# A change to a kernel

A Trainium2 kernel in raw Bass. Each change is traced through the code before it is run; then its result is given, and at the end why.

## The inputs

From the reference program:

~~~python
kernel_name = 'mk_xattn_ffn_d1_seqx_r8_f1d4cc'
~~~

The reference program's inputs, by name, type and shape:

~~~text
x: float32 [16, 64, 512]
ctx_4096: float32 [16, 64, 512]
fside_Bx32xSxS2_0: float32 [16, 32, 64, 64]
mask_BxSxS2_bk0: bool [16, 64, 64]
L0_xattn_Wq: float32 [512, 4096]
L0_xattn_Wk: float32 [512, 4096]
L0_xattn_Wv: float32 [512, 4096]
L0_xattn_Wo: float32 [4096, 512]
L0_ffn_base_W: float32 [512, 512]
L0_ffn_base_b: float32 [512]
L0_ffn_router_W: float32 [15, 512]
L0_ffn_router_b: float32 [15]
L0_ffn_A: float32 [8, 16, 512]
L0_ffn_B: float32 [8, 512, 16]
L0_ffn_expert_map: int32 [15]
~~~

## The kernel

This version passes the check below. Parts that the changes do not touch are left out, as marked.

~~~python
from contextlib import ExitStack
import concourse.bass as bass
from concourse import mybir
F32 = mybir.dt.float32
F32R = mybir.dt.float32r
U32 = mybir.dt.uint32
U8 = mybir.dt.uint8
I32 = mybir.dt.int32
ALU = mybir.AluOpType
ACT = mybir.ActivationFunctionType
AX = mybir.AxisListType
P = 128
B, S, D, H, DH = 16, 64, 512, 32, 128
T = B * S
NT = T // P
DC = D // P
# ... lines 17 to 36 left out
QB = QA + 1
# ... lines 38 to 65 left out
def xattn_ffn(nc, x, ctx_in, bias_in, mask_in, Wq, Wk, Wv, Wo, base_W, base_b, router_W, router_b,
# ... lines 67 to 69 left out
    out_d = out.rearrange("(a c) s d -> (c s) a d", c=2)
# ... lines 71 to 81 left out
    x_hbm = nc.dram_tensor("x_hbm", (NT, P, D), F32).ap()
    w_hbm = nc.dram_tensor("w_hbm", (NFW, P, D), F32).ap()
    p_hbm = nc.dram_tensor("p_hbm", (H, P, NB * S), F32).ap()
    with ExitStack() as stack:
# ... lines 86 to 95 left out
        wo = [[at(f"wo_{part}{i}", R0 + 32768 + 8192 * i + 4096 * n, [P, 2, D], F32R)
# ... lines 97 to 99 left out
        a_raw = at("a_raw", R0 + 18432, [P, D])
        r_raw = at("r_raw", R0 + 20480, [32, D])
        a_back, r_back, b_back = w_stage[1], w_stage[2], w_stage[0]
        bw_raw = at("bw_raw", R0 + 24576, [P, DC, D])
        r0 = R0 + 49152
        bb = at("bb", r0, [P, D])
# ... lines 106 to 129 left out
        fw = [at("fw_hi_", R1 + 32768, [P, DC, D], F32R), at("fw_lo_", R1 + 40960, [P, DC, D], F32R)]
# ... lines 131 to 134 left out
        bt = [at("bt_hi", R2 + 8192, [P, D], F32R), at("bt_lo", R2 + 10240, [P, D], F32R)]
        R3 = 129024
        ctx = at("ctx", R3, [P, NT, D])
        y = at("y", R3, [P, NT, D])
# ... lines 139 to 154 left out
        xn = at("xn", R5 + 4096, [P, 2, D])
# ... lines 156 to 158 left out
        wo_raw = at("wo_raw", R5 + 12288, [P, 2, D])
# ... lines 160 to 163 left out
        xn2 = at("xn2", R6, [P, NX, D])
        hwT_hi = at("hwT_hi", R6 + 8192, [P, 2, P], F32R)
        hwT_lo = at("hwT_lo", R6 + 8192 + 1024, [P, 2, P], F32R)
# ... lines 167 to 190 left out
        pF = [pY[0], pY[1], pP[0], pP[1]]
# ... lines 192 to 223 left out
        stored = sem("stored")
# ... lines 225 to 253 left out
        yb_made, f_full, out_made = sem("yb_made"), sem("f_full"), sem("out_made")
        block = stack.enter_context(nc.Block())
        def ffn_weight(n, part):
# ... lines 257 to 263 left out
            else:
                dst, src = bt[part][:, :].rearrange("p (c m) -> p c m", c=DC), b_back[:, :, :]
# ... lines 266 to 270 left out
        def raw_block(w, r, c):
            raw, width = raw_of(w)
            return raw[:, 2 * r:2 * r + 2, c * width:(c + 1) * width]
# ... lines 274 to 324 left out
        def _(sp):
# ... lines 326 to 428 left out
                    store(n - 1, 2, c21_made)
                if 17 <= n < 29 and n % 3 == 2:
                    x_back((n - 17) // 3)
                if n != Q0:
                    store(n, 3, c22_made)
                if n in (0, 4, 8):
                    load_wv(n // 4 + 1)
                if n == 6:
                    for t in range(NT):
                        sp.wait_ge(turned, 8)
                        sp.dma_start(y[:, t, :], x_d[:, t, :]).then_inc(ld_x[t], 16)
                if n == 7:
                    for f in range(2):
                        for i in range(2):
                            sp.dma_start(mask8[64 * f:64 * f + 64, i::2, :], mask_d[f, i]).then_inc(ld_mask, 16)
                if n in (9, 10):
                    sp.wait_ge(prod, DONE[0, 7])
                    load_wk(n - 5)
                if n == 20:
                    load_wo(0)
                if n in (28, 29):
                    sp.wait_ge(as_lo, 8)
                    load_bias(n - 28)
            load_wk(QA - 10)
            store(QA, 0, c11_made)
            sp.wait_ge(s_full, 2)
            load_k(1)
            for h in (2, 3):
                sp.wait_ge(s_read, h - 1)
                load_bias(h)
            store(QA, 3, c22_made)
            store(QA, 1, c12_made)
            sp.wait_ge(prod, DONE[QA, 4])
            load_v(0)
            store(QA, 2, c21_made)
            load_wk(QA - 9)
            sp.wait_ge(wo_l, 1)
            load_wo(1)
            for i in range(NP - 1):
                if i + 2 < NP:
                    sp.wait_ge(s_full, 2 * i + 4)
                    load_k(i + 2)
                    for s in range(2):
                        sp.wait_ge(s_read, 2 * i + 3 + s)
                        load_bias(2 * i + 4 + s)
                if i + 24 < NSET:
                    load_wk(i + 24)
                sp.wait_ge(o_full, 4 * (i + 1))
                if i == 0:
                    for n in range(4):
                        sp.wait_ge(put[0][n], 16 * (QA // 2 + 1))
                load_v(i + 1)
                h = 2 * i + 2
                if by_blocks(h):
                    store_p(h)
                    store_p(h + 1)
                    load_p(h)
                    load_p(h + 1)
                if i + 2 < NP:
                    sp.wait_ge(wo_l, i + 2)
                    load_wo(i + 2)
                if i == 1:
                    sp.dma_start(bw_raw[:, :, :], bw_d).then_inc(ld_ffn, 16)
                    sp.dma_start(rb[:, :], router_b.partition_broadcast(P)).then_inc(ld_small, 16)
                    sp.dma_start(mapi[:, :], emap.partition_broadcast(P)).then_inc(ld_small, 16)
                if 4 <= i < 8:
                    load_w(i - 4)
                if 3 <= i < 7:
                    store_w(i - 3)
                if 5 <= i < 9:
                    load_b(i - 5)
                if i == 7:
                    sp.dma_start(a_raw[:, :], a_d).then_inc(ld_a, 16)
                    sp.wait_ge(r_clear, 1)
                    sp.dma_start(r_raw[0:NR, :], router_W).then_inc(ld_a, 16)
                if 9 <= i < 12:
                    load_w(i - 5)
                if 8 <= i < 11:
                    store_w(i - 4)
                if i == 12:
# ... lines 509 to 517 stand in the diff
            pool.wait_ge(made0, 1)
            nc.gpsimd.affine_select(out=ident[:, :], in_=ident[:, :], compare_op=ALU.not_equal, fill=1.0,
                                    base=0, pattern=[[-1, P]], channel_multiplier=1).then_inc(made, 1)
            nc.gpsimd.memset(mhalf[:, :], -0.5).then_inc(made0, 1)
            pool.wait_ge(made0, 2)
            def rstd_of(n):
                pool.wait_ge(ve_made, n + 1)
                b = n % NX
                nc.gpsimd.tensor_tensor(rstd[:, b:b + 1], ve[:, b:b + 1], mhalf[:, :], ALU.pow).then_inc(rstd_made, 1)
            def sums_of_b(w):
                tw = tw_of(w)
                wait_raw(pool, w)
                if w == 4:
                    for slot in TW:
                        pool.wait_ge(w_lo[slot], 4)
                pool.wait_ge(w_lo[3], w)
                nc.gpsimd.tensor_tensor(tw[:, 0, :, :], raw_block(w, 1, 1), raw_block(w, 0, 1), ALU.subtract
                                        ).then_inc(tw_made, 1)
                pool.wait_ge(w_lo[2], w)
                pool.wait_ge(tw_made, 4 * w + 1)
                nc.gpsimd.tensor_tensor(tw[:, 1, :, :], tw[:, 0, :, :], raw_block(w, 0, 0), ALU.add
                                        ).then_inc(tw_made, 1)
                pool.wait_ge(w_lo[4], w)
                nc.gpsimd.tensor_tensor(tw[:, 2, :, :], raw_block(w, 0, 1), raw_block(w, 0, 0), ALU.subtract
                                        ).then_inc(tw_made, 1)
                pool.wait_ge(w_lo[6], w)
                pool.wait_ge(tw_made, 4 * w + 2)
                nc.gpsimd.tensor_tensor(tw[:, 3, :, :], raw_block(w, 1, 0), tw[:, 1, :, :], ALU.subtract
                                        ).then_inc(tw_made, 1)
            def add_mask(h):
                pool.wait_ge(ld_bias[h % 2], 64 * (h // 2 + 1))
                b = bias[h % 2]
                nc.gpsimd.tensor_tensor(b[:, :, :], b[:, :, :], madd[:, :, :], ALU.add).then_inc(bias_made, 1)
            for n in range(QA + 1):
                if n in (1, 5, 9):
                    sums_of_b(n // 4 + 1)
                if n >= NV - 1:
                    sums_of_b(wset(n + 1))
                if n == Q0 - 1:
                    pool.wait_ge(mask_made, 1)
                    add_mask(0)
                    add_mask(1)
                if 15 <= n < 27 and n % 3 == 0:
                    rstd_of((n - 15) // 3 * 2)
                    rstd_of((n - 15) // 3 * 2 + 1)
            for i in range(NP):
                if i + 22 < NSET:
                    sums_of_b(i + 22)
                if i + 1 < NP:
                    add_mask(2 * i + 2)
                    add_mask(2 * i + 3)
                if i == 6:
                    pool.wait_ge(put_w, 48)
                    nc.gpsimd.memset(r_raw[:, :], 0.0).then_inc(r_clear, 1)
            pool.wait_ge(ld_small, 48)
            for t in range(NT):
                b = t % NX
                if t >= NX:
                    pool.wait_ge(xn2_made, t - NX + 1)
                rstd_of(NT + t)
                pool.wait_ge(rstd_made, NT + t + 1)
                nc.gpsimd.tensor_scalar(shift[:, b:b + 1], mv[:, b, 0:1], rstd[:, b:b + 1], -1.0, ALU.mult,
                                        ALU.mult).then_inc(shift_made, 1)
        @block.scalar
        def _(act):
            act.wait_ge(made0, 2)
            nc.scalar.activation(warm[:, :], mhalf[:, :], ACT.Exp).then_inc(warmed, 1)
            def copy_p1(n):
                act.wait_ge(prod, DONE[n, 1])
                if n >= 2:
                    act.wait_ge(c11_made, n)
                nc.scalar.copy(c1_s[:, :], x_bank(n)[:, :]).then_inc(c1_made, 1)
            def copy_u(n):
                act.wait_ge(prod, DONE[n, 6])
                if n >= 2:
                    act.wait_ge(c21_made, n - 1)
                nc.scalar.copy(u_s[n % 2][:, :], x_bank(n)[:, :]).then_inc(u_made, 1)
            def copy_v(n):
                act.wait_ge(prod, DONE[n, 5])
                if n >= 1:
# ... lines 598 to 736 left out
            w2 = next_set(QB)
# ... lines 738 to 755 left out
            higher(w2, 0)
            copy_u(QB)
            exp(1, 1)
            higher(w2, 1)
            higher(w2, 2)
            copy_v(QB)
            higher(w2, 3)
            higher(w2, 4)
# ... lines 764 to 766 left out
            higher(w2, 5)
            higher(w2, 6)
# ... lines 769 to 835 left out
            for t in range(NT):
                act.wait_ge(hwT_full, t + 1)
                nc.scalar.copy(hwT_hi[:, t % 2, :], pTurn[t % 2][:, 0:P]).then_inc(hwT_h, 1)
        @block.vector
        def _(dve):
            def lower(dst, src, hi, done):
                nc.vector.tensor_tensor(dst, src, hi.bitcast(F32), ALU.subtract).then_inc(done, 1)
            def lower_w(w, slot):
                dve.wait_ge(w_hi[slot], w + 1)
                lower(w_part(w, 1)[:, slot, :, :], w_source(w, slot), w_part(w, 0)[:, slot, :, :], w_lo[slot])
            def make_c11(n):
# ... lines 847 to 849 left out
                nc.vector.tensor_tensor(piece(n, 0), y_bank(n)[:, :], c1_s[:, :], ALU.add).then_inc(c11_made, 1)
            def make_c22(n):
# ... lines 852 to 854 left out
                nc.vector.tensor_tensor(piece(n, 3), y_bank(n)[:, :], v_s[:, :], ALU.add).then_inc(c22_made, 1)
            def make_c21(n):
                dve.wait_ge(prod, DONE[n, 4])
                wait_piece(dve, n, 2)
                nc.vector.tensor_tensor(piece(n, 2), y_bank(n)[:, :], u_s[n % 2][:, :], ALU.add).then_inc(c21_made, 1)
# ... lines 860 to 867 left out
            def sums_of_a(j):
# ... lines 869 to 885 left out
                nc.vector.tensor_tensor(s1, rows_[:, 0:2], rows_[:, 2:4], ALU.add).then_inc(sum_step, 1)
# ... lines 887 to 903 left out
            def plus_eps(n):
                b = n % NX
                nc.vector.tensor_scalar(ve[:, b:b + 1], mv[:, b, 1:2], EPS, None, ALU.add
# ... lines 907 to 943 left out
            def first_t2():
                dve.wait_ge(tw_made, 1)
                nc.vector.tensor_tensor(twv[:, 1, :, :], twv[:, 0, :, :], raw_block(0, 0, 0), ALU.add
# ... lines 947 to 955 left out
            lower_w(0, 0)
            first_low(1)
            lower_w(0, 1)
# ... lines 959 to 966 left out
            lower_w(0, 5)
            sums_of_a(1)
            lower_w(0, 3)
            sums_low(1)
            lower_w(0, 2)
# ... lines 972 to 975 left out
            lower_w(0, 4)
# ... lines 977 to 979 left out
            lower_w(0, 6)
# ... lines 981 to 985 left out
            for n in range(3, QA):
# ... lines 987 to 989 left out
                if w is not None:
                    lower_w(w, 0)
                if late is not None:
                    lower_w(late, 5)
                if n >= NV:
                    make_c11(n)
                if w is not None:
                    lower_w(w, 1)
                make_c21(n - 1)
                if late is not None:
                    lower_w(late, 6)
                if j is not None:
                    sums_of_a(j)
                if w is not None:
                    lower_w(w, 2)
                    lower_w(w, 3)
# ... lines 1006 to 1012 left out
                if w is not None:
                    lower_w(w, 4)
                if n == 15:
                    dve.wait_ge(ld_mask, 64)
                    nc.vector.tensor_scalar(madd[:, :, :], mask8[:, :, :], -NEG, NEG, ALU.mult, ALU.add
# ... lines 1018 to 1036 left out
            def add_tile(pair, t):
# ... lines 1038 to 1040 left out
                nc.vector.tensor_tensor(y[:, t, :], y[:, t, :], y_bank_of(pair, t)[:, :], ALU.add).then_inc(y_added, 1)
            def biased(h):
# ... lines 1043 to 1048 left out
                nc.vector.scalar_tensor_tensor(out=pr[h % 2][:, :, :],
                                               in0=s_bank(h)[:, :].rearrange("p (b k) -> p b k", k=S),
                                               scalar=SCALE, in1=bias[h % 2][:, :, :], op0=ALU.mult,
                                               op1=ALU.add).then_inc(s_read, 1)
# ... lines 1053 to 1061 left out
                                        ALU.mult).then_inc(sm_step, 1)
            def invert_last(h):
                s = h % 2
                dve.wait_ge(exp_made, NB * (h + 1))
                nc.vector.reciprocal(rs[:, s, :], sm[:, s, :]).then_inc(sm_step, 1)
                dve.wait_ge(sm_step, 4 * last_pair + 3 + 2 * s)
                nc.vector.tensor_tensor(rs[:, s, :], rs[:, s, :], some[:, :], ALU.mult).then_inc(sm_step, 1)
            def turn_weights(m, dst, src):
                nc.vector.transpose(dst.rearrange("p g (c q) -> p c g q", c=DC),
                                    src.rearrange("p (c g q) -> p c g q", c=DC, g=4)).then_inc(wt_made, 1)
            def prepare_ffn(i):
                if 3 <= i < 7:
                    dve.wait_ge(ld_ffn, 16)
                    if i == 6:
                        dve.wait_ge(put_w, 16)
                    turn_weights(i - 3, w_stage[(i - 3) % 3][:, :, :], bw_raw[:, i - 3, :])
                elif i == 8:
                    dve.wait_ge(ld_a, 32)
                    dve.wait_ge(put_w, 64)
                    turn_weights(DC, w_stage[0][:, :, :], a_raw[:, :])
                elif i == 9:
                    dve.wait_ge(put_w, 80)
                    turn_weights(DC + 1, w_stage[0][0:32, :, :], r_raw[:, :])
                elif i == 10:
                    dve.wait_ge(put_w, 96)
                    dve.wait_ge(ld_ffn, 16 * (1 + DC))
                    turn_weights(DC + 2, w_stage[0][:, :, :], b_raw[:, :, :].rearrange("p o n -> p (o n)"))
            def weights(h):
                dve.wait_ge(sm_step, 4 * (h // 2) + 4 + (2 * (h % 2) if h // 2 == last_pair else 0))
                nc.vector.tensor_tensor(pr[h % 2][:, :, :], pr[h % 2][:, :, :],
                                        rs[:, h % 2, :].unsqueeze(2).to_broadcast([P, NB, S]),
                                        ALU.mult).then_inc(p_made, 1)
            def turn_blocks(h):
                dve.wait_ge(p_made, h + 1)
                if h >= 4:
                    dve.wait_ge(put_p[h % 2], 16 * (h // 2 - 1))
                nc.vector.transpose(pb[h % 2][:, :, :].rearrange("p a (j q) -> p j a q", q=32),
                                    pr[h % 2][:, :, :].rearrange("p (j a) (k q) -> p j (a k) q", a=2, q=32)
                                    ).then_inc(pb_made, 1)
            def o_low(h, n):
                s = h % 2
                dve.wait_ge(o_hi, 2 * h + n + 1)
                o = oT_of(h // 2)
                lower(of_parity(o[1], s, n), pO_of[s][n][:, :].rearrange("p (t q) -> p t q", q=S),
                      of_parity(o[0], s, n), o_lo)
            def lower_wo(i):
                dve.wait_ge(wo_h, i + 1)
                hi, lo = wo[i % 2]
                lower(lo[:, :, :], wo_raw[:, :, :], hi[:, :, :], wo_l)
            def lower_of(w, slot):
                if w is not None:
                    lower_w(w, slot)
            n, w, late = QA, next_set(QA), late_set(QA)
            w2 = next_set(QB)
            lower_w(w, 0)
            lower_w(late, 5)
            make_c11(n)
            lower_w(w, 1)
            make_c21(n - 1)
            lower_w(late, 6)
            lower_w(w, 2)
            lower_w(w, 3)
            biased(0)
            largest(0)
            biased(1)
            largest(1)
            make_c22(n)
            lower_w(w, 4)
            lower_w(w, 5)
            make_c21(n)
            lower_w(w, 6)
            make_c11(QB)
            lower_w(w2, 0)
            lower_w(w2, 1)
            lower_w(w2, 2)
            invert(0)
            weights(0)
            make_c22(QB)
            weights(1)
            lower_w(w2, 3)
# ... lines 1142 to 1149 stand in the diff
                h = 2 * i
                biased(h + 2)
                largest(h + 2)
                biased(h + 3)
                largest(h + 3)
                o_low(h, 0)
                if i == 0:
                    make_c11(n)
                o_low(h, 1)
                o_low(h + 1, 0)
# ... lines 1160 to 1165 stand in the diff
                    lower_of(w, 1)
                add_tile(i, 0)
                if i == 0:
                    lower_of(w, 1)
                invert(i + 1)
                add_tile(i, 1)
                weights(h + 2)
                turn_blocks(h + 2)
                if i == NP - 3:
                    make_c22(n)
                    add_tile(i, 2)
                    weights(h + 3)
                    turn_blocks(h + 3)
                    add_tile(i, 3)
                    make_c21(n)
                    add_tile(i, 4)
                    break
                add_tile(i, 2)
                weights(h + 3)
                turn_blocks(h + 3)
                add_tile(i, 3)
                lower_of(w, 2)
                make_c22(n)
                lower_of(w, 3)
# ... lines 1190 to 1201 stand in the diff
                    dve.wait_ge(msk, 2)
                    for e in range(E):
                        nc.vector.tensor_scalar(onehot[:, e, :], mapf[:, :], float(e), None, ALU.is_equal
                                                ).then_inc(sel_made, 1)
            i = NP - 2
            h = 2 * i
            biased(h + 2)
            largest(h + 2)
            biased(h + 3)
            largest(h + 3)
            lower_wo(i)
            o_low(h, 0)
            o_low(h, 1)
            add_tile(i - 1, 5)
            o_low(h + 1, 0)
            o_low(h + 1, 1)
            add_tile(i - 1, 6)
            add_tile(i - 1, 7)
            invert_last(h + 2)
            weights(h + 2)
            turn_blocks(h + 2)
            add_tile(i, 0)
            invert_last(h + 3)
            weights(h + 3)
            turn_blocks(h + 3)
            add_tile(i, 1)
            add_tile(i, 2)
            lower_wo(NP - 1)
            add_tile(i, 3)
            split_ffn(0)
            add_tile(i, 4)
            split_ffn(1)
            add_tile(i, 5)
            split_ffn(2)
            add_tile(i, 6)
            o_low(h + 2, 0)
            o_low(h + 2, 1)
            o_low(h + 3, 0)
            o_low(h + 3, 1)
            add_tile(i, 7)
            for part in range(3, NFW):
                split_ffn(part)
            dve.wait_ge(sel_made, E)
            for part in range(2):
                ins = nc.vector.memset(ar[part][:, :, ER + NR:GW].bitcast(U32), 0)
            ins.then_inc(sel_made, 1)
            def chain(ins, n):
                ins.then_inc(r_step, 1)
                dve.wait_ge(r_step, n + 1)
            def two(bank_):
                return bank_[:, :].rearrange("p (t n) -> p t n", t=2)
            def keep(k):
                n = k * RB
                tiles = slice(k * NRB, (k + 1) * NRB)
                dve.wait_ge(g_full, (k + 1) * NRB)
                for i in (2 * k, 2 * k + 1):
                    ins = nc.vector.tensor_tensor(lg[:, 2 * i:2 * i + 2, :], two(pG[i])[:, :, ER:ER + NR],
                                                  rb[:, :].unsqueeze(1).to_broadcast([P, 2, NR]), ALU.add)
                    chain(ins, n + i - 2 * k)
                chain(nc.vector.tensor_reduce(lmax[:, tiles], lg[:, tiles, :], AX.X, ALU.max), n + 2)
                nc.vector.tensor_tensor(lg[:, tiles, :], lg[:, tiles, :],
                                        lmax[:, tiles].unsqueeze(2).to_broadcast([P, NRB, NR]), ALU.subtract
                                        ).then_inc(lg_made, 1)
                dve.wait_ge(ex_made, k + 1)
                chain(nc.vector.tensor_reduce(esum[:, tiles], ex[:, tiles, :], AX.X, ALU.add), n + 3)
                for t in range(k * NRB, (k + 1) * NRB):
                    ins = nc.vector.max(top[:, t, :], ex[:, t, :])
                chain(ins, n + 4)
                nc.vector.reciprocal(rsum[:, tiles], esum[:, tiles]).then_inc(r_step, 1)
                for t in range(k * NRB, (k + 1) * NRB):
                    ins = nc.vector.match_replace(left[:, t, :], top[:, t, :], ex[:, t, :], -1.0)
                chain(ins, n + 6)
                chain(nc.vector.scalar_tensor_tensor(out=kept[:, tiles, :], in0=left[:, tiles, :], scalar=0.0,
                                                     in1=ex[:, tiles, :], op0=ALU.is_lt, op1=ALU.mult), n + 7)
            def weigh(k):
                n = k * RB
                tiles = slice(k * NRB, (k + 1) * NRB)
                chain(nc.vector.tensor_tensor(ew[:, :, :, :], onehot[:, :, :].unsqueeze(1).to_broadcast([P, NRB, E, NR]),
                                              kept[:, tiles, :].unsqueeze(2).to_broadcast([P, NRB, E, NR]),
                                              ALU.mult), n + 8)
                chain(nc.vector.tensor_reduce(we[:, tiles, :], ew[:, :, :, :], AX.X, ALU.add), n + 9)
                chain(nc.vector.tensor_tensor(wn[:, tiles, :], we[:, tiles, :],
                                              rsum[:, tiles].unsqueeze(2).to_broadcast([P, NRB, E]), ALU.mult), n + 10)
                for t in range(k * NRB, (k + 1) * NRB):
                    nc.vector.tensor_tensor(hw[:, t, :].rearrange("p (e r) -> p e r", e=E),
                                            two(pG[t // 2])[:, t % 2, 0:ER].rearrange("p (e r) -> p e r", e=E),
                                            wn[:, t, :].unsqueeze(2).to_broadcast([P, E, R]), ALU.mult
                                            ).then_inc(hw_made, 1)
            add_tile(last_pair, 0)
            for i in range(NT + 3):
                if i < NT:
                    dve.wait_ge(y_added, last_pair * NT + i + 1)
                    sums(NT + i, i)
                    if i + 1 < NT and i > 0:
                        add_tile(last_pair, i + 1)
                    if i >= NX:
                        dve.wait_ge(shift_made, i - NX + 1)
                    moments(NT + i)
                    add_eps(NT + i)
                    if i == 0:
                        add_tile(last_pair, 1)
                if i >= 3:
                    t = i - 3
                    dve.wait_ge(turned_hi, t + 1)
                    cols = slice(t * P, (t + 1) * P)
                    lower(xT_lo[:, :, cols], pTurn[t % 2][:, :].rearrange("p (c t) -> p c t", c=DC),
                          xT_hi[:, :, cols], turned_lo)
            def lower_hw(t):
                dve.wait_ge(hwT_h, t + 1)
                lower(hwT_lo[:, t % 2, :], pTurn[t % 2][:, 0:P], hwT_hi[:, t % 2, :], hwT_l)
            def plus_bb(t):
                nc.vector.tensor_tensor(y[:, t, :], y[:, t, :], bb[:, :], ALU.add).then_inc(yb_made, 1)
            keep(0)
            weigh(0)
            keep(1)
            lower_hw(0)
            lower_hw(1)
            weigh(1)
            dve.wait_ge(xn2_made, NT)
            plus_bb(0)
            for t in range(NT):
                if t + 1 < NT:
# ... lines 1324 to 1330 stand in the diff
        def _(pe):
            def product(bank_, pairs, first=True, last=True, read_between=False):
                terms = [(a[i], b[j]) for a, b in pairs for i, j in ((0, 0), (1, 0), (0, 1))]
                for n, (a, b) in enumerate(terms):
                    mm = nc.tensor.matmul(bank_, a, b, start=first and n == 0, stop=last and n == len(terms) - 1,
                                          skip_group_check=read_between)
                return mm
            def of_slots(j, slot, w):
                cols, hi, lo = tile_cols(j), w_part(w, 0), w_part(w, 1)
                return [((co_hi[:, slot, c, cols], co_lo[:, slot, c, cols]), (hi[:, slot, c, :], lo[:, slot, c, :]))
                        for c in range(2)]
            def times(n, p):
                w, slot = wset(n), SLOT[p]
                pe.wait_ge(w_lo[slot], w + 1)
                if n < 4 or n in (7, Q0):
                    j = 7 if n == Q0 else n % 7
                    if 2 <= slot <= 5:
                        pe.wait_ge(as_lo, SUM_ORDER.index(j) + 1)
                    else:
                        pe.wait_ge(a6_lo if slot == 6 else a01_lo, j + 1)
                if p in (1, 2):
                    before = n - 1 if n > QB + 1 else n - 2
                    if n == QB:
                        pe.wait_ge(s_read, p)
                    elif n == 2:
                        pe.wait_ge(c12_made if p == 1 else c22_made, 1)
                    elif before >= 0:
                        pe.wait_ge(c12_made if p == 1 else c21_made, before + 1)
                else:
                    pe.wait_ge({6: c1_made, 7: c11_made, 5: u_made, 3: v_made, 4: c22_made}[p],
                               n + 1 if p in (7, 4) else n)
                hi, lo = w_part(w, 0), w_part(w, 1)
                if n < NV:
                    pairs = of_slots(tokens_of(n), slot, w)
                else:
                    ah, al = (xo_hi, xo_lo) if is_q(n) else (co_hi, co_lo)
                    pairs = [((hi[:, slot, c, :], lo[:, slot, c, :]), (ah[:, slot, c, :], al[:, slot, c, :]))
                             for c in range(2)]
                dst = (x_bank if p in (1, 6, 5, 3) else y_bank)(n)
                product(dst[:, :], pairs, first=p in (1, 2, 7), last=p in (2, 3, 4), read_between=True).then_inc(prod, 1)
            def turn(src, dst):
                for c in range(DC):
                    mm = nc.tensor.transpose(dst[:, c * P:(c + 1) * P], src[:, c * P:(c + 1) * P], ident[:, :])
                mm.then_inc(turned, 1)
            def turn_ctx(t, dst):
                pe.wait_ge(ld_ctx[t], 16)
                turn(ctx[:, t, :], dst)
            def turn_pair(j):
                if j == 2:
                    pe.wait_ge(kept0_made, 2)
                else:
                    pe.wait_ge(a6_lo, j - 1)
                turn_ctx(j, first_turn(j))
                turn_ctx(j + 4, second_turn(j))
            def warm_up(count, n=P, bank_=pY[1]):
                for _ in range(count):
                    nc.tensor.transpose(bank_[0:n, 0:n], ident[0:n, 0:n], ident[0:n, 0:n])
            pe.wait_ge(made, 1)
            cols0 = tile_cols(0)
            a21_b12 = [((a21[0][:, c, :], a21[1][:, c, :]), (b12[0][:, c, :], b12[1][:, c, :])) for c in range(2)]
            a11_b12 = [((co_hi[:, 0, c, cols0], co_lo[:, 0, c, cols0]), (b12[0][:, c, :], b12[1][:, c, :]))
                       for c in range(2)]
            a21_b11 = [((a21[0][:, c, :], a21[1][:, c, :]), (wv_hi[:, 0, c, :], wv_lo[:, 0, c, :])) for c in range(2)]
            a22_b21 = [((co_hi[:, 6, c, cols0], co_lo[:, 6, c, cols0]), (wv_hi[:, 1, c, :], wv_lo[:, 1, c, :]))
                       for c in range(2)]
            a12_b22 = [((co_hi[:, 1, c, cols0], co_lo[:, 1, c, cols0]), (wv_hi[:, 5, c, :], wv_lo[:, 5, c, :]))
                       for c in range(2)]
            a22_b22 = [((co_hi[:, 6, c, cols0], co_lo[:, 6, c, cols0]), (wv_hi[:, 5, c, :], wv_lo[:, 5, c, :]))
                       for c in range(2)]
            warm_up(8)
            turn_ctx(0, first_turn(0))
            warm_up(12)
            warm_up(26, 32)
            turn_ctx(1, first_turn(1))
            pe.wait_ge(w_lo[0], 1)
            pe.wait_ge(a01_lo, 1)
            product(pP[0][:, :], of_slots(0, 0, 0), last=False)
            times(1, 1)
            turn_ctx(4, second_turn(0))
            pe.wait_ge(w_lo[1], 1)
            product(pP[0][:, :], of_slots(0, 1, 0), first=False).then_inc(prod, 1)
# ... lines 1412 to 1414 left out
            product(pP[1][:, :], a21_b11, last=False)
            pe.wait_ge(a6_lo, 1)
            product(pP[1][:, :], a22_b21, first=False).then_inc(prod, 1)
            pe.wait_ge(c11_made, 1)
            pe.wait_ge(b12_l, 1)
            product(pP[0][:, :], a11_b12, last=False)
            pe.wait_ge(w_lo[5], 1)
            product(pP[0][:, :], a12_b22, first=False).then_inc(prod, 1)
            pe.wait_ge(c21_made, 1)
            product(pP[1][:, :], a21_b12, last=False)
            product(pP[1][:, :], a22_b22, first=False).then_inc(prod, 1)
# ... lines 1426 to 1462 left out
                    if blk == NB // 2:
                        pe.wait_ge(c22_made if s else c21_made, n + 1)
                    for half in range(2):
                        b = 4 * (blk // 2) + 2 * half + blk % 2
                        mm = nc.tensor.matmul(s_bank(h)[64 * half:64 * half + 64, blk * S:(blk + 1) * S],
                                              q[:, s, b * S:(b + 1) * S], k[:, s, b * S:(b + 1) * S],
                                              start=True, stop=True)
                mm.then_inc(s_full, 1)
            def turn_p(h):
                pe.wait_ge(p_made, h + 1)
                for j in range(NB // 2):
                    mm = nc.tensor.transpose(pT_of[h % 2][:, j * P:(j + 1) * P],
                                             pr[h % 2][:, 2 * j:2 * j + 2, :].rearrange("p a k -> p (a k)"), ident[:, :])
                mm.then_inc(t_full, 1)
            def times_v(h):
                s = h % 2
                if s == 0:
                    pe.wait_ge(ld_v, 16 * (h // 2 + 1))
                if by_blocks(h):
                    pe.wait_ge(o_lo, 4 * (h // 2))
                    pe.wait_ge(ld_p[s], 64 * (h // 2))
                else:
                    pe.wait_ge(t_made, h + 1)
                for t in range(NT):
                    for d in range(2):
                        for i in range(2):
                            rows = slice(64 * i, 64 * i + 64)
                            o = pO_of[s][i][64 * d:64 * d + 64, t * S:(t + 1) * S]
                            if by_blocks(h):
                                p = pT[s][rows, :, :].rearrange("p (f g t) (u q) -> p f g t u q", f=2, g=2, u=2)[
                                    :, t % 2, :, t // 4, t // 2 % 2, :]
                                o = o.rearrange("p (g q) -> p g q", g=2)
                            else:
                                p = pT[s][rows, t, :]
                            mm = nc.tensor.matmul(o, (v if h >= 2 else v0)[rows, t, s * DH + 64 * d:s * DH + 64 * d + 64],
                                                  p, start=True, stop=True)
                            if t == NT - 1 and d == 1:
                                mm.then_inc(o_full, 1)
            def times_wo(pair, t, heads=(0, 1)):
                if pair < last_pair:
                    if t == 0:
                        pe.wait_ge(wo_l, pair + 1)
                        pe.wait_ge(o_lo, 4 * (pair + 1))
                    if t < 2:
                        pe.wait_ge(s_read, 2 * pair + (3 + t if pair < last_pair - 1 else 4))
                    elif pair == last_pair - 1:
                        pe.wait_ge(y_added, pair * NT + t - 3)
                    elif pair < last_pair - 2 or t != 6:
                        pe.wait_ge(y_added, pair * NT + t - 1)
                dst = y_bank_of(pair, t)
                cols = slice(t * P, (t + 1) * P)
                o, w = oT_of(pair), wo[pair % 2]
                mm = product(dst[:, :], [((o[0][:, i, cols], o[1][:, i, cols]), (w[0][:, i, :], w[1][:, i, :]))
                                         for i in heads], first=heads[0] == 0, last=heads[-1] == 1)
                if heads[-1] == 1:
                    mm.then_inc(y_full, 1)
            n = QA
            times(n, 1)
            times(n - 1, 3)
            times(n, 2)
            times(n - 1, 4)
            for p in (6, 7, 5):
                times(n, p)
            scores(0)
            scores(1)
            times(n, 3)
            times(QB, 1)
            times(n, 4)
            for p in (2, 6, 7, 5):
                times(QB, p)
            times(QB + 1, 1)
            times(QB, 3)
            times(QB, 4)
            for i in range(NP - 2):
                n = QA + 2 + i
                h = 2 * i
                if i == 0:
                    turn_p(h)
                    turn_p(h + 1)
                scores(h + 2)
# ... lines 1543 to 1549 stand in the diff
                    times(n, p)
                times_wo(i, 0)
                times_wo(i, 1)
                times(n, 5)
                times_wo(i, 2)
                if i < NP - 3:
                    times_wo(i, 3)
                    times(n, 3)
                    times_wo(i, 4)
                    times_wo(i, 5)
                    times(n, 4)
                    times_wo(i, 6)
                    times_wo(i, 7)
                else:
                    times(n, 3)
                    times_wo(i, 3)
                    times(n, 4)
                    times_wo(i, 4)
            i = NP - 2
            h = 2 * i
            scores(h + 2)
            scores(h + 3)
            times_v(h)
            times_v(h + 1)
            for t in range(5, NT):
                times_wo(i - 1, t)
            for t in range(NT - 1):
                times_wo(i, t)
            times_v(h + 2)
            times_v(h + 3)
            times_wo(i, NT - 1)
            def turn_last(t):
                pe.wait_ge(xn2_made, t + 1)
                if t >= 2:
                    pe.wait_ge(turned_lo, t - 1)
                turn(xn2[:, t % NX, :], pTurn[t % 2])
            def xt_parts(t):
                cols = slice(t * P, (t + 1) * P)
                return [(xT_hi[:, c, cols], xT_lo[:, c, cols]) for c in range(DC)]
            def h_and_logits(t):
                pe.wait_ge(turned_lo, t + 1)
                if t == 0:
                    pe.wait_ge(fw_lo, NFW)
                    pe.wait_ge(sel_made, E + 1)
                product(pG[t // 2][:, t % 2 * ARW:t % 2 * ARW + GW],
                        [(xt, (ar[0][:, c, 0:GW], ar[1][:, c, 0:GW])) for c, xt in enumerate(xt_parts(t))]
                        ).then_inc(g_full, 1)
            def base(t):
                if t >= 4:
                    pe.wait_ge(out_made, t - 3)
                elif t >= 2:
                    pe.wait_ge(hw_made, NRB)
                product(pF[t % 4][:, :], [(xt, (fw[0][:, c, :], fw[1][:, c, :])) for c, xt in enumerate(xt_parts(t))],
                        last=False)
            def turn_hw(t):
                pe.wait_ge(hw_made, t + 1)
                if t >= 2:
                    pe.wait_ge(hwT_l, t - 1)
                nc.tensor.transpose(pTurn[t % 2][:, 0:P], hw[:, t, :], ident[:, :]).then_inc(hwT_full, 1)
            def lora(t):
                pe.wait_ge(hwT_l, t + 1)
                product(pF[t % 4][:, :], [((hwT_hi[:, t % 2, :], hwT_lo[:, t % 2, :]), (bt[0][:, :], bt[1][:, :]))],
                        first=False).then_inc(f_full, 1)
            pe.wait_ge(wo_l, last_pair + 1)
            pe.wait_ge(o_lo, 2 * H - 2)
            pe.wait_ge(y_added, last_pair * NT - 2)
            for t in range(4):
                times_wo(last_pair, t, heads=(0,))
            pe.wait_ge(o_lo, 2 * H)
            for t in range(4):
                times_wo(last_pair, t, heads=(1,))
            for i in range(4, NT + 7):
                if i < NT:
                    pe.wait_ge(y_added, last_pair * NT + (i - 3))
                    times_wo(last_pair, i)
                if 5 <= i < NT + 5:
                    turn_last(i - 5)
                if i >= 7:
                    h_and_logits(i - 7)
                    if i == NT + 2:
                        pe.wait_ge(y_added, (last_pair + 1) * NT)
            base(0)
            base(1)
            turn_hw(0)
            turn_hw(1)
            base(2)
            lora(0)
            for t in range(2, NT - 2):
                turn_hw(t)
                base(t + 1)
                lora(t - 1)
            turn_hw(NT - 2)
            lora(NT - 3)
            turn_hw(NT - 1)
            base(NT - 1)
            lora(NT - 2)
            lora(NT - 1)
_INS = ["x", "ctx_4096", "fside_Bx32xSxS2_0", "mask_BxSxS2_bk0", "L0_xattn_Wq", "L0_xattn_Wk", "L0_xattn_Wv",
        "L0_xattn_Wo", "L0_ffn_base_W", "L0_ffn_base_b", "L0_ffn_router_W", "L0_ffn_router_b", "L0_ffn_A",
        "L0_ffn_B", "L0_ffn_expert_map"]
def kernel(**inputs):
    import numpy as _np
    import concourse.bacc as _bacc
    from concourse import mybir as _mybir
    from concourse.bass_utils import run_bass_kernel_spmd as _run
    nc = _bacc.Bacc("TRN2", target_bir_lowering=False, num_devices=1)
    arrays, args = {}, []
    for name in _INS:
        a = _np.ascontiguousarray(inputs[name])
        arrays[f"in_{name}"] = a
        args.append(nc.dram_tensor(f"in_{name}", a.shape, _mybir.dt.from_np(a.dtype), kind="ExternalInput").ap())
    out = nc.dram_tensor("out_0", (B, S, D), _mybir.dt.float32, kind="ExternalOutput").ap()
    xattn_ffn(nc, *args, out)
    r = _run(nc, [arrays], core_ids=[0])
    return r.results[0]["out_0"]
~~~

## The check

Each version is built for the chip and then run in the instruction-level simulator with its race detector on. The run must end, and the outputs must be finite and agree with the reference within bounds. A version can fail by a data race, a semaphore race, a deadlock, NaN or inf, wrong values, a read of memory that it has not written, or a refusal by the build. The simulator fills memory that was never written with NaN and refuses most reads of bytes that still belong to an earlier tile.

## Change 1, to the kernel above

~~~diff
--- before.py
+++ after.py
@@ -509,9 +509,11 @@
                     sp.wait_ge(wt_made, NFW)
                     sp.dma_start(bb[:, :], base_b.partition_broadcast(P)).then_inc(ld_small, 16)
             for t in range(NT):
-                sp.wait_ge(out_made, t + 1)
-                sp.dma_start(out_d[:, t, :], y[:, t, :]).then_inc(stored, 16)
-            sp.wait_ge(stored, 16 * NT)
+                width = D // 2 if t == NT - 1 else D
+                for c in range(0, D, width):
+                    sp.wait_ge(out_made, t + 1 + c // width)
+                    sp.dma_start(out_d[:, t, c:c + width], y[:, t, c:c + width]).then_inc(stored, 16)
+            sp.wait_ge(stored, 16 * (NT + 1))
         @block.gpsimd
         def _(pool):
             nc.gpsimd.memset(ident[:, :], 0.0).then_inc(made0, 1)
@@ -1142,8 +1144,6 @@
             lower_w(w2, 4)
             make_c21(QB)
             lower_wo(0)
-            lower_w(w2, 5)
-            lower_w(w2, 6)
             for i in range(NP - 2):
                 n = QA + 2 + i
                 w = next_set(n)
@@ -1160,6 +1160,9 @@
                 if i:
                     make_c11(n)
                 o_low(h + 1, 1)
+                if i == 0:
+                    lower_w(w2, 5)
+                    lower_w(w2, 6)
                 lower_of(w, 0)
                 prepare_ffn(i)
                 if i:
@@ -1190,12 +1193,15 @@
                 lower_of(w, 4)
                 add_tile(i, 4)
                 lower_of(w, 5)
-                lower_wo(i + 1)
+                if i:
+                    lower_wo(i + 1)
                 add_tile(i, 5)
                 make_c21(n)
                 add_tile(i, 6)
                 lower_of(w, 6)
                 add_tile(i, 7)
+                if i == 0:
+                    lower_wo(i + 1)
                 if i == 3:
                     dve.wait_ge(ld_small, 32)
                     nc.vector.tensor_copy(mapf[:, :], mapi[:, :]).then_inc(msk, 1)
@@ -1324,7 +1330,10 @@
                     plus_bb(t + 1)
                 dve.wait_ge(f_full, t + 1)
                 dve.wait_ge(yb_made, t + 1)
-                nc.vector.tensor_tensor(y[:, t, :], y[:, t, :], pF[t % 4][:, :], ALU.add).then_inc(out_made, 1)
+                width = D // 2 if t == NT - 1 else D
+                for c in range(0, D, width):
+                    nc.vector.tensor_tensor(y[:, t, c:c + width], y[:, t, c:c + width], pF[t % 4][:, c:c + width],
+                                            ALU.add).then_inc(out_made, 1)
                 if t + 2 < NT:
                     lower_hw(t + 2)
         @block.tensor
@@ -1543,7 +1552,7 @@
                 scores(h + 3)
                 times_v(h)
                 products = [1, 2, 6, 7] if i else [2, 6, 7]
-                if i % 4 == 3:
+                if i % 4 == 3 or i % 4 == 0 and i:
                     times(n, products.pop(0))
                 times_v(h + 1)
                 for p in products:
~~~

### Trace

1. The diff in order.
   - SP tail: the store of `y[:, t, :]` for `t == NT - 1` becomes two stores of 256 columns, with waits on `out_made` and a final wait on `stored`.
   - DVE before the loop: `lower_w(w2, 5)` and `lower_w(w2, 6)` are removed (`w_lo[5]`, `w_lo[6]`).
   - DVE loop, `i == 0`: the same two calls return after `o_low(h + 1, 1)`.
   - DVE loop: `lower_wo(1)` moves from before `add_tile(0, 5)` to after `add_tile(0, 7)` (`wo_l`).
   - DVE tail: the final add for `t = 7` is split in two (`y`, `pF[3]`, `out_made`).
   - PE loop: for `i = 4, 8, 12` the call `times(n, 1)` moves before `times_v(h + 1)`.

2. Output counts. D = 512 and NT = 1024/128 = 8. For t = 0 the width is 512, so c = 0, the add makes `out_made` 1, and SP waits for 1. For t = 4 both say 5. For t = 7 the width is 256 and c = 0, 256; the adds make 8 and 9, and SP waits for `t + 1 + c // width` = 8, then 9. Stores number 7 + 2 = 9, and `16 * (NT + 1)` = 144 = 9 * 16. The count matches.

3. Does another reader of `out_made` misread the extra increment? `base(t)` waits for `out_made` at t - 3, at most 4, which precedes the split. The second add touches columns 256 to 511 of `y[:, 7, :]`, while the store released at 8 reads 0 to 255. The bytes are disjoint. Both adds follow `f_full` at 8 and `yb_made` at 8. Each has one PSUM input, one SBUF input and an fp32 SBUF output, legal for VectorE. The only wait on `stored` is for the full total, so the Trainium skill's warning about partial DMA counts on a shared semaphore does not bite.

4. Which products need slots 5 and 6 of w2? The prologue of PE names B22 as `wv_hi[:, 5, ...]`, and its use with `c12` fits product 3. In `times`, slot 6 is paired with `a6_lo`, the A22 factor of product 4. Products 1 and 2 use slots 0 and 1, and 6, 7, 5 use slots 2 to 4, all still lowered before the loop. The SLOT table itself is left out.

5. Can PE reach what DVE now requires first? DVE before the moved calls executes `biased(2)`, `largest(2)`, `biased(3)`, `largest(3)`, `o_low(0, 0)`, `make_c11(n)`, `o_low(0, 1)`, `o_low(1, 0)` and `o_low(1, 1)`. PE at i = 0 has already issued `times(QB + 1, 1)` (slot 0), then does `turn_p(0)`, `turn_p(1)`, `scores(2)`, `scores(3)`, `times_v(0)`, `times_v(1)`, then products 2, 6, 7. None uses slot 5 or 6. `make_c11` adds `c1_s` to the y bank, whose content at that point is product 2, on slot 1. Products 3 and 4 come after `times_wo(0, 3)` and `times_wo(0, 5)`; DVE has lowered both slots before `add_tile(0, 0)`. No cycle there.

6. Can SP or Pool be held by the late `w_lo` and starve DVE? From `load_wk(QA - 9)` followed by `load_wk(i + 24)`, QA reads as 32, and from Pool's `sums_of_b(i + 22)`, w2 reads as set 22. Pool at i = 0 runs `sums_of_b(22)`, waiting for `w_lo[6]` at 22, which set 21 gives; then `add_mask(2)` and `add_mask(3)`, which feed `biased(2)` and `biased(3)`. Only `sums_of_b(23)` at i = 1 needs `w_lo[6]` at 23, and `add_mask(4)` behind it is needed at DVE's i = 1. SP may hold at `load_wk(24)` until slots 5 and 6 are done, but biases 2 and 3, k(1) and v(0) are all loaded before the loop. Even a hold at `load_wk(23)` would leave these available, and set 23 is first wanted after the moved calls.

7. Could the raw set 22 or its high parts be overwritten before the late reads? `load_wk` and `higher` are left out. The earlier DVE loop lowers `late` slots 5 and 6 one trip late, so their release cannot depend on slot 4 being the last. For computed sums the printed Pool line `wait_ge(w_lo[6], w)` protects slot 6 explicitly. A high part is also read by products 3 and 4, which wait for `w_lo[slot]`, so a reuse tied to those products follows the lowering. Nothing printed opens a race; the exact release waits stay unseen.

8. `lower_wo(1)` now follows `add_tile(0, 7)`. Its data is `wo_raw` and `wo[1]`. `times_wo(0, t)` needs only `wo_l` at 1, so `add_tile(0, 5)` to `(0, 7)` proceed. PE first needs `wo_l` at 2 at `times_wo(1, 0)`. SP waits `wo_l` at 2 before `load_wo(2)`, so `wo_raw` keeps its contents until the delayed read. SP's later loads, `load_k(3)` and biases 6 and 7, are not needed to finish PE's trip 0. The `wo_l` sequence stays 1, 2, 3: for i = 1 the old position gives 3. No count is lost or doubled.

9. PE at i = 4, n = 38: `products` is [1, 2, 6, 7] and product 1 is popped, then 2, 6, 7. The order of `prod` increments is unchanged because `times_v` increments `o_full`, so DONE keeps its meaning. At i = 12, n = 46 the same holds; i = 13 has remainder 1 and i = 0 is excluded by `and i`.

10. Does early product 1 hold PE in a cycle? It waits for `w_lo[0]` of its set, issued by DVE in trip i - 1, and, as n > QB + 1, for `c12_made` at n, from product 3 of trip i - 1. DVE need not pass an `o_low(h + 1, ...)` of the current trip. ACT's c12 copy order lies in omitted lines; product 3 of n - 1 was issued well before, and the i = 3, 7, 11 trips make the same demand of it. The printed lines give even trips no other wait.

11. Does early product 1 collide with `times_v` or `times_wo` in PSUM? `pO_of[s][i]` takes 512 fp32 columns for four tensors, so four banks, plus two score banks, leaves two, matching the single-buffered `before = n - 1`. `times_wo` waits for `s_read` at t < 2, then for `y_added` with a lag of two, which fits the score banks. The x bank is thus guarded by `c12_made`. By the Trainium skill's TensorE page, MATMULs start and complete in program order, so, different row tiles of one tiling mode in one bank and quadrant apart, the swap with `times_v(h + 1)` adds no PE write hazard. The bank assignments themselves are omitted.

12. Weighing. Counts close on printed lines, semaphore order and slot use only in part. The riskiest new access is the late `lower_w(w2, 5)` and `(w2, 6)`, closed against PE by `pe.wait_ge(w_lo[slot], w + 1)` and, for the sums, against Pool by `pool.wait_ge(w_lo[6], w)`. A residual risk is a deadlock through ACT's unseen order at i = 4, 8, 12. The forecast is that the version passes.

Verdict before the run: it passes the check (chance of passing: 87 in 100).

### Result

The version passed the check.

## Why change 1 passed

A near version failed with a data race:

~~~text
PsumBankConflict: PSUM bank conflict (core 0): DVE READ(pP1) and the earlier PE WRITE(pP1) both use PSUM bank 1, partitions 0-31, and nothing orders them: the earlier instruction is PE instruction #4717 and engine DVE is only synchronized with PE instructions through #4714.
Prior Instruction I-11812 :  PE Matmult out=[dt.float32@pP1_set+256:[[512, 128], [1, 256]]] in=[dt.float32r@bt_lo_96_set+256:[[512, 128], [1, 256]], dt.float32r@hwT_hi_137_set+128:[[256, 128], [1, 128]]] start_tensor_calc=False stop_tensor_calc=True tile_size=(128, 128) tile_position=(0, 0)  update:S[f_full]++1
[cut]
~~~

From that version to this one:

~~~diff
--- before.py
+++ after.py
@@ -1329,8 +1329,8 @@
                 if t + 1 < NT:
                     plus_bb(t + 1)
+                dve.wait_ge(f_full, t + 1)
                 dve.wait_ge(yb_made, t + 1)
                 width = D // 2 if t == NT - 1 else D
                 for c in range(0, D, width):
-                    dve.wait_ge(f_full, t + 1 + c // width)
                     nc.vector.tensor_tensor(y[:, t, c:c + width], y[:, t, c:c + width], pF[t % 4][:, c:c + width],
                                             ALU.add).then_inc(out_made, 1)
@@ -1618,9 +1618,6 @@
             def lora(t):
                 pe.wait_ge(hwT_l, t + 1)
-                width = D // 2 if t == NT - 1 else D
-                for c in range(0, D, width):
-                    product(pF[t % 4][:, c:c + width], [((hwT_hi[:, t % 2, :], hwT_lo[:, t % 2, :]),
-                                                         (bt[0][:, c:c + width], bt[1][:, c:c + width]))],
-                            first=False, read_between=width < D).then_inc(f_full, 1)
+                product(pF[t % 4][:, :], [((hwT_hi[:, t % 2, :], hwT_lo[:, t % 2, :]), (bt[0][:, :], bt[1][:, :]))],
+                        first=False).then_inc(f_full, 1)
             pe.wait_ge(wo_l, last_pair + 1)
             pe.wait_ge(o_lo, 2 * H - 2)
~~~

The likeliest break was the split of the last output add. For `t == NT - 1`, `pF[t % 4]` is `pF[3]`, which is `pP[1]`, and both half-width adds read that one bank. They are safe because `dve.wait_ge(f_full, t + 1)` stands before the column loop, and `lora(7)` raises `f_full` to 8 only on the last matmul of one full-width product. No PE write to this bank follows in the printed code.

The near version also split `lora` and waited for `t + 1 + c // width`. A product has three terms. PE #4717 writes `pP1_set+256`, 256 columns wide, from `bt_lo` and `hwT_hi`: the third term of the second half. DVE was synchronized only through #4714, three instructions earlier, which fits the last matmul of the first half. Its add could therefore read columns 0 to 255 while PE wrote 256 to 511. The message calls this a conflict on bank 1, partitions 0-31. The skill's PSUM page gives the same rule: different engines need ordering by bank and quadrant, and disjoint columns do not help.

On the output side, adds give `out_made` 9, and nine stores give `stored` 144, the value waited for.

The trace in hindsight. The forecast was right. Step 3 decided it: "Both adds follow `f_full` at 8". It tested disjoint bytes only for `y` against the store and never named the bank shared by the two PSUM reads, which is the rule the near version broke. Steps 4, 7, 10 and 11 rested on left-out lines: the SLOT table, `load_wk` and `higher`, the producer of `c12_made`, and the bank assignments. The pass settles, for the simulator, the doubt over a deadlock at i = 4, 8, 12 and over the late reads of slots 5 and 6. It settles nothing about the chip.

To carry over. When a PSUM evacuation is split into column ranges, check that every matmul into that bank and quadrant is ordered against each partial read: complete before it, or held by a wait until that read is done. Separate columns with separate semaphore counts do not keep PE and VectorE apart.
